# A change to a kernel

A Trainium2 kernel in Tile for eight cores. Each change is traced through the code before it is run; then its result is given, and at the end why.

## The inputs

From the reference program:

~~~python
kernel_name = 'mk_cond_seq_d1_seqx_r2_440f1b'
~~~

The reference program's inputs, by name, type and shape, before any split over the cores:

~~~text
x: bfloat16 [8, 512, 576]
cond_1152: bfloat16 [8, 576]
L0_cond_qkv_w: bfloat16 [576, 1728]
L0_cond_qkv_b: bfloat16 [1728]
L0_cond_out_w: bfloat16 [576, 576]
L0_cond_out_b: bfloat16 [576]
L0_cond_w1: bfloat16 [576, 2304]
L0_cond_b1: bfloat16 [2304]
L0_cond_w2: bfloat16 [2304, 576]
L0_cond_b2: bfloat16 [576]
L0_cond_ada_w: bfloat16 [576, 3456]
L0_cond_ada_b: bfloat16 [3456]
~~~

## The kernel

This version passes the check below.

~~~python
import contextlib
from concourse import bass, mybir
from concourse.masks import make_identity
from concourse.libnrt import PhysicalAddress
from concourse.replica_groups import get_dma_mask_from_physical, logical_to_physical_core_id
BF = mybir.dt.bfloat16
F32 = mybir.dt.float32
I32 = mybir.dt.int32
AX = mybir.AxisListType.X
ACT = mybir.ActivationFunctionType
ALU = mybir.AluOpType
B, T, D, H, HD, E = 8, 512, 576, 16, 36, 4
F = E * D
EPS = 1e-6
KC = [(112 * i, 112) for i in range(4)] + [(448, 128)]
NT = T // 128
NM = F // 128
LIMIT = 70.0 * 6.0
def input_shard_spec():
    ax = ("core_a", "core_b", "hbm")
    return {"x": (ax, None, None), "cond_1152": (ax, None)}
def kernel(tc, ins, outs):
    nc = tc.nc
    x, c = ins["x"], ins["cond_1152"]
    qkv_w, qkv_b = ins["L0_cond_qkv_w"], ins["L0_cond_qkv_b"]
    out_w, out_b = ins["L0_cond_out_w"], ins["L0_cond_out_b"]
    w1, b1 = ins["L0_cond_w1"], ins["L0_cond_b1"]
    w2, b2 = ins["L0_cond_w2"], ins["L0_cond_b2"]
    ada_w, ada_b = ins["L0_cond_ada_w"], ins["L0_cond_ada_b"]
    out = outs[0]
    def row_ap(src, offset, dims):
        a = src[:].copy()
        return bass.AP(tensor=a.tensor, offset=a.offset + offset, ap=[list(d) for d in dims])
    with (
        tc.sbuf_pool(name="w", bufs=1) as wp,
        tc.sbuf_pool(name="act", bufs=1) as ap_,
        tc.sbuf_pool(name="p", bufs=5) as pp,
        tc.sbuf_pool(name="tmp", bufs=2) as tp,
        tc.tile_pool(name="dram", bufs=1, space=bass.MemoryType.DRAM) as dp,
        contextlib.ExitStack() as banks,
    ):
        def psum(ns, np_):
            banks.close()
            return (
                banks.enter_context(tc.psum_pool(name="ps_s", bufs=ns, reuse_waits="tile")),
                banks.enter_context(tc.psum_pool(name="ps_p", bufs=np_, reuse_waits="tile")),
            )
        pss, psp = psum(2, 4)
        identf = wp.tile([128, 128], F32, name="identf")
        make_identity(nc, identf[:])
        nc.scalar.preload_act_table_set("natural_log_exp_and_others")
        zero = wp.tile([128, T], BF, name="zero")
        nc.vector.memset(zero[:], 0.0)
        vec1 = wp.tile([32, 128], BF, name="vec1")
        vec2 = wp.tile([64, 128], BF, name="vec2")
        nc.vector.memset(vec1[:], 0.0)
        nc.vector.memset(vec2[:], 0.0)
        xt = wp.tile([128, NT, D], BF, name="xt")
        ada01 = wp.tile([128, 5, 2 * D], BF, name="ada01", tag="ada01")
        ada25 = wp.tile([128, 5, 4 * D], BF, name="ada25", tag="big")
        wqkv = wp.tile([128, 5, 3 * D], BF, name="wqkv", tag="wqkv")
        wo = wp.tile([128, 5, D], BF, name="wo")
        w1s = wp.tile([128, 5, F], BF, name="w1s")
        w2s = wp.tile([128, NM, D], BF, name="w2s")
        b2r = wp.tile([128, D], BF, name="b2r")
        bg = wp.tile([128, 4, 144], BF, name="bg")
        def load_kc(dst, src, c0, c1, eng, d0=None):
            e0 = c0 if d0 is None else d0
            e1 = e0 + c1 - c0
            eng.dma_start(out=dst[:112, 0:4, e0:e1], in_=src[0:448, c0:c1].rearrange("(k p) c -> p k c", p=112))
            eng.dma_start(out=dst[:, 4, e0:e1], in_=src[448:576, c0:c1])
        xv = x[0].rearrange("(p t) d -> p t d", t=NT)
        nc.sync.dma_start(out=xt[:, 0:2, :], in_=xv[:, 0:2, :])
        nc.sync.dma_start(out=xt[:, 2:4, :], in_=xv[:, 2:4, :])
        nc.scalar.dma_start(out=vec1[10:15, :], in_=row_ap(c, 0, [(112, 5), (1, 128)]))
        nc.sync.dma_start(out=vec1[0:10, :], in_=row_ap(ada_b, 0, [(D, 2), (112, 5), (1, 128)]))
        load_kc(ada01, ada_w, 0, 2 * D, nc.sync)
        for n in range(2):
            nc.gpsimd.dma_start(
                out=vec2[33 + 4 * n : 37 + 4 * n, :].rearrange("j (g d) -> j g d", g=4),
                in_=row_ap(qkv_b, n * D, [(144, 4), (36, 4), (1, 32)]),
            )
        qb = wp.tile([33, 2 * D], BF, name="qb")
        nc.gpsimd.dma_start(out=qb[32:33, :], in_=row_ap(qkv_b, 0, [(2 * D, 1), (1, 2 * D)]))
        nc.gpsimd.dma_start(out=vec2[0:18, :], in_=row_ap(b1, 0, [(128, NM), (1, 128)]))
        nc.gpsimd.dma_start(out=vec2[18:23, :], in_=row_ap(qkv_b, 2 * D, [(112, 5), (1, 128)]))
        for c0, c1 in ((0, 288), (D, D + 288), (288, D), (D + 288, 2 * D), (2 * D, 3 * D)):
            load_kc(wqkv, qkv_w, c0, c1, nc.sync)
        load_kc(ada25, ada_w, 2 * D, 6 * D, nc.sync, 0)
        for g in range(4):
            nc.sync.dma_start(out=bg[32 * g : 32 * g + 32], in_=row_ap(ada_b, 2 * D + 144 * g, [(0, 32), (D, 4), (1, 144)]))
        load_kc(wo, out_w, 0, D, nc.sync)
        nc.sync.dma_start(out=wo[112:113, 0, :], in_=row_ap(out_b, 0, [(D, 1), (1, D)]))
        nc.sync.dma_start(out=b2r[:], in_=row_ap(b2, 0, [(0, 128), (1, D)]))
        w2v = w2[:, :].rearrange("(k p) c -> p k c", p=128)
        def load_w2(a, b):
            nc.sync.dma_start(out=w2s[:, a:b, :], in_=w2v[:, a:b, :])
        load_w2(0, NM)
        nc.sync.dma_start(out=w1s[:, 0:4, :], in_=w1[0:512, :].rearrange("(k p) c -> p k c", p=128))
        for n in range(2):
            nc.sync.dma_start(out=w1s[64 * n : 64 * n + 64, 4, 0 : F // 2], in_=w1[512:576, n * F // 2 : (n + 1) * F // 2])
        ident = wp.tile([128, 128], BF, name="ident")
        gm = wp.tile([128, 4], F32, name="gm")
        jm = wp.tile([128, 4], F32, name="jm")
        sm = wp.tile([128, 4], F32, name="sm")
        qm = wp.tile([128, 1], F32, name="qm")
        perm = wp.tile([128, 128], BF, name="perm")
        ones = wp.tile([128, 1], F32, name="ones")
        nhalf = wp.tile([128, 1], F32, name="nhalf")
        epsb = wp.tile([128, 1], F32, name="epsb")
        vT1 = wp.tile([128, 32], F32, name="vT1")
        vT2 = wp.tile([128, 64], F32, name="vT2")
        yT = ap_.tile([128, 5, T], BF, name="yT", tag="yT")
        qT = ap_.tile([128, 5, T], BF, name="qT", tag="qT")
        kT = ap_.tile([128, 8, T], BF, name="kT", tag="kT")
        V = ap_.tile([128, NT, H, HD + 1], BF, name="V", tag="V")
        qam = wp.tile([128, 5], F32, name="qam")
        kam = wp.tile([128, 5], F32, name="kam")
        wx = wp.tile([128, 5, 128], BF, name="wx")
        xb = ap_.tile([128, NT, D], F32, name="xb")
        scb = wp.tile([128, 5, 32], BF, name="scb")
        b2m = wp.tile([128, D], F32, name="b2m")
        attn = ap_.tile([128, NT, H, HD], BF, name="attn")
        atn = attn[:].rearrange("p t h d -> p t (h d)")
        x2 = ap_.tile([128, NT, D], F32, name="x2")
        aT = ap_.tile([128, 5, T], BF, name="aT")
        y2T = ap_.tile([128, 5, T], BF, name="y2T", tag="yT")
        ET = mybir.EngineType
        order = lambda: tc.manual_schedule(engines={ET.PE, ET.Activation, ET.DVE, ET.Pool})
        def mods_rows(ms, dt, eng):
            ps = psp.tile([128, 2, 144], F32, name="mrow_ps", tag="p")
            for kk, (k0, kn) in enumerate(KC):
                for g in range(4):
                    mov = ada25[:kn, kk, :].rearrange("p (m c) -> p m c", m=4)[:, ms, 144 * g : 144 * g + 144]
                    nc.tensor.matmul(ps[32 * g : 32 * g + 32], scb[:kn, kk, :], mov, start=kk == 0, stop=kk == 4)
            r = wp.tile([128, 2, 144], dt, name=f"mrow{dt}")
            nc.vector.tensor_add(r[:], ps[:], bg[:, ms, :])
            d = dp.tile([2, 4, 144], dt, name=f"mrow_d{dt}")
            eng.dma_start(out=d[:].rearrange("n g c -> g n c"), in_=r[:].rearrange("(g r) n c -> g r n c", g=4)[:, 0])
            return d
        def ln_stats(src, name):
            st = tp.tile([128, 2, 6], F32, name=name + "_st")
            for hf in range(2):
                nc.vector.bn_stats(st[:, hf, :], src[:, hf * 288 : hf * 288 + 288])
            mv = tp.tile([128, 2], F32, name=name + "_mv")
            nc.vector.bn_aggr(mv[:], st[:])
            return mv
        def ln_norm(src, t, mv, rs, name):
            xn = ap_.tile([128, D], BF, name=f"{name}_xn{t}", tag=f"xn{t}")
            nc.vector.tensor_scalar(xn[:], src, mv[:, 0:1], rs[:], ALU.subtract, ALU.mult)
            return xn
        def affine(eng, dst, src, mul, add):
            if eng == 0:
                nc.vector.tensor_scalar(dst, src, mul, add, ALU.mult, ALU.add)
            else:
                nc.scalar.activation(dst, src, ACT.Identity, bias=add, scale=mul)
        with order():
            nc.gpsimd.memset(ones[:], 1.0)
            nc.gpsimd.memset(nhalf[:], -0.5)
            nc.gpsimd.memset(epsb[:], EPS)
            for n in range(2):
                nc.gpsimd.tensor_copy(
                    vec2[32:33, :].rearrange("p (g n j d) -> p n g j d", g=4, n=2, j=4)[:, n],
                    qb[32:33, n * D : n * D + D].rearrange("p (j g d) -> p g j d", j=4, g=4)[:, :, :, 32:36],
                )
            nc.vector.tensor_copy(ident[:], identf[:])
            nc.vector.reduce_sum(gm[:], identf[:].rearrange("p (g r) -> p g r", g=4), axis=AX)
            for j in range(4):
                nc.vector.reduce_sum(jm[:, j : j + 1], identf[:].rearrange("p (g r) -> p g r", g=4)[:, :, 4 * j : 4 * j + 4], axis=mybir.AxisListType.XY)
            nc.vector.reduce_sum(sm[:], identf[:].rearrange("p (g r) -> p r g", g=4)[:, 16:20, :], axis=AX)
            nc.vector.reduce_sum(qm[:], jm[:], axis=AX)
            mvs, rss, xns = [], [], []
            ypair = [[None, None], [None, None]]
            qps = pss.tile([128, 2, T], F32, name="qps", tag="s")
            kps = pss.tile([128, 2, T], F32, name="kps", tag="s")
            qps = [qps[:, j, :] for j in range(2)]
            kps = [kps[:, j, :] for j in range(2)]
            def warm(n):
                for _ in range(n):
                    nc.tensor.matmul(qps[0], zero[:, 0:128], zero[:], start=True, stop=True)
            def ln1_rs(t):
                lv = tp.tile([128, 1], F32, name=f"lv{t}")
                nc.scalar.activation(lv[:], mvs[t][:, 1:2], ACT.Ln, bias=epsb[:])
                rs = tp.tile([128, 1], F32, name=f"rs{t}")
                nc.scalar.activation(rs[:], lv[:], ACT.Exp, scale=-0.5)
                rss.append(rs)
            def ln1_T(t, xn):
                if t % 2 == 0:
                    ypair[t // 2] = [psp.tile([128, 4, 256], BF, name=f"yps{t}{j}", tag="p") for j in range(2)]
                for kk, (k0, kn) in enumerate(KC):
                    nc.tensor.transpose(ypair[t // 2][kk % 2][:kn, kk // 2, t % 2 * 128 : t % 2 * 128 + 128], xn[:, k0 : k0 + kn], ident[:])
            m01_ps = [kps[1][:, 0:10]] * 2
            m01 = wp.tile([128, 10], F32, name="m01")
            def m01_mm(a, b):
                for ci in range(a, b):
                    c0 = KC[ci][0]
                    for kk, (k0, kn) in enumerate(KC):
                        for n in range(2):
                            nc.tensor.matmul(
                                m01_ps[ci][:, 2 * ci + n : 2 * ci + n + 1], ada01[:kn, kk, n * D + c0 : n * D + c0 + 128], sc[:kn, kk : kk + 1],
                                start=ci in (0, 2) and kk == 0 and n == 0, stop=kk == 4, skip_group_check=True,
                            )
            def m01_add(a, b):
                cs = slice(2 * a, 2 * b)
                bias = vT1[:, 0:10].rearrange("p (n c) -> p c n", n=2)[:, a:b, :]
                nc.vector.tensor_add(m01[:, cs].rearrange("p (c n) -> p c n", n=2), m01_ps[a][:, cs].rearrange("p (c n) -> p c n", n=2), bias)
            def y_evac(half, kks):
                for kk in kks:
                    kn = KC[kk][1]
                    affine(kk % 2, yT[:kn, kk, half * 256 : half * 256 + 256], ypair[half][kk % 2][:kn, kk // 2, :], m01[:kn, 2 * kk + 1 : 2 * kk + 2], m01[:kn, 2 * kk : 2 * kk + 1])
            warm(6)
            v_ps = psp.tile([128, 32], BF, name="v_ps", tag="p")
            nc.tensor.transpose(v_ps[:], vec1[:], ident[:32, :32])
            warm(5)
            mvs.append(ln_stats(xt[:, 0, :], "ln10"))
            nc.vector.tensor_copy(vT1[:], v_ps[:])
            nc.vector.tensor_scalar_add(vT1[:, 5:10], vT1[:, 5:10], 1.0)
            cT = vT1[:, 10:15]
            sig = wp.tile([128, 5], F32, name="sig")
            nc.scalar.activation(sig[:], cT, ACT.Exp, scale=-1.0)
            ln1_rs(0)
            mvs.append(ln_stats(xt[:, 1, :], "ln11"))
            ln1_rs(1)
            nc.vector.tensor_scalar_add(sig[:], sig[:], 1.0)
            nc.vector.reciprocal(sig[:], sig[:])
            xns.append(ln_norm(xt[:, 0, :], 0, mvs[0], rss[0], "ln1"))
            ln1_T(0, xns[0])
            sc = wp.tile([128, 5], BF, name="sc")
            nc.vector.tensor_mul(sc[:], sig[:], cT)
            xns.append(ln_norm(xt[:, 1, :], 1, mvs[1], rss[1], "ln1"))
            ln1_T(1, xns[1])
            warm(1)
            mvs.append(ln_stats(xt[:, 2, :], "ln12"))
            ln1_rs(2)
            mvs.append(ln_stats(xt[:, 3, :], "ln13"))
            ln1_rs(3)
            m01_mm(0, 2)
            m01_add(0, 2)
            y_evac(0, (0, 1))
            m01_ps += [psp.tile([128, 10], F32, name="m01b_ps", tag="p")] * 3
            m01_mm(2, 5)
            m01_add(2, 5)
            y_evac(0, (2, 3, 4))
            xns.append(ln_norm(xt[:, 2, :], 2, mvs[2], rss[2], "ln1"))
            xns.append(ln_norm(xt[:, 3, :], 3, mvs[3], rss[3], "ln1"))
            def heads_mm(ps, col, kk, cols, a=0):
                kn = KC[kk][1]
                for g in range(4):
                    c0 = col + HD * g
                    nc.tensor.matmul(ps[32 * g : 32 * g + 32, cols], wqkv[:kn, kk, c0 : c0 + 32], yT[:kn, kk, a + cols.start : a + cols.stop], start=kk == 0, stop=kk == 4)
            def qk_half(half, cols, pss_):
                for kk in range(5):
                    for col, ps in zip(cols, pss_):
                        heads_mm(ps, col, kk, slice(half * 256, half * 256 + 256))
            qk_half(0, (0, 144), qps)
            ln1_T(2, xns[2])
            ln1_T(3, xns[3])
            y_evac(1, range(5))
            qk_half(0, (D, D + 144), kps)
            v2_ps = psp.tile([128, 64], BF, name="v2_ps", tag="p")
            nc.tensor.transpose(v2_ps[:], vec2[:], ident[:64, :64])
            nc.vector.tensor_copy(vT2[:], v2_ps[:])
            qk_half(1, (0, 144), qps)
            qk_half(1, (D, D + 144), kps)
            nc.gpsimd.memset(perm[:], 0.0)
            pv4 = perm[:].rearrange("p (g r) -> p g r", g=4)
            nc.gpsimd.tensor_copy(pv4[:, :, 0:16], identf[:].rearrange("p (g r) -> p g r", g=4)[:, :, 16:32])
            for n in range(2):
                for kk, (k0, kn) in enumerate(KC):
                    nc.gpsimd.tensor_copy(
                        wx[:kn, kk, :].rearrange("p (g n j d) -> p n g j d", g=4, n=2, j=4)[:, n],
                        wqkv[:kn, kk, n * D : n * D + D].rearrange("p (j g d) -> p g j d", j=4, g=4)[:, :, :, 32:36],
                    )
            nc.gpsimd.memset(V[:, :, :, HD : HD + 1], 1.0)
            nc.gpsimd.tensor_copy(scb[:], sc[:].unsqueeze(2).broadcast_to([128, 5, 32]))
            nc.gpsimd.memset(aT[96:128, 0, :], 1.0)
            def proj(lhs_of):
                ps = psp.tile([128, T], F32, name="proj", tag="p")
                for kk, (k0, kn) in enumerate(KC):
                    nc.tensor.matmul(ps[:], lhs_of(kk, kn), yT[:kn, kk, :], start=kk == 0, stop=kk == 4)
                return ps
            def absmax(dst, src):
                nc.vector.tensor_reduce(dst, src, AX, ALU.max, apply_absolute_value=True)
            def qk_tile(k, j, ps, eng, a=0, b=T):
                dst, bias = (kT if k else qT)[:, j, :], vT2[:, 33 + 4 * k + j : 34 + 4 * k + j]
                if eng:
                    nc.scalar.activation(dst[:, a:b], ps, ACT.Identity, bias=bias)
                else:
                    nc.vector.tensor_scalar_add(dst[:, a:b], ps, bias)
                if b == T and not (k and j == 3):
                    absmax((kam if k else qam)[:, j : j + 1], dst)
            def qk_piece(k, j, a=0, b=T):
                ps = psp.tile([128, b - a], F32, name="hproj", tag="p")
                for kk in range(5):
                    heads_mm(ps, k * D + 144 * j, kk, slice(0, b - a), a)
                qk_tile(k, j, ps[:], 0, a, b)
            exm = wp.tile([128, 1], BF, name="exm")
            qk = wp.tile([128, 5], F32, name="qk")
            ex = wp.tile([128, T], BF, name="ex")
            kx = wp.tile([128, T], BF, name="kx")
            def extras():
                ps = proj(lambda kk, kn: wx[:kn, kk, :])
                nc.scalar.activation(ex[:], ps[:], ACT.Identity, bias=vT2[:, 32:33])
                absmax(exm[:], ex[:])
            def extras_k():
                ps = psp.tile([128, T], F32, name="kxps", tag="p")
                nc.tensor.matmul(ps[:], perm[:], ex[:], start=True, stop=True)
                nc.scalar.copy(kx[:], ps[:])
            def extras_max():
                ps = psp.tile([128, 1], F32, name="kxm", tag="p")
                nc.tensor.matmul(ps[:], perm[:], exm[:], start=True, stop=True)
                nc.vector.scalar_tensor_tensor(qk[:, 4:5], exm[:], qm[:], ps[:], ALU.mult, ALU.mult)
            def v_mm(t, h0, h1, a=0, b=5, ps=None):
                if ps is None:
                    ps = psp.tile([128, HD * (h1 - h0)], F32, name="vps", tag="p")
                for kk in range(a, b):
                    kn = KC[kk][1]
                    nc.tensor.matmul(ps[:, :], yT[:kn, kk, t * 128 : t * 128 + 128], wqkv[:kn, kk, 2 * D + HD * h0 : 2 * D + HD * h1], start=kk == 0, stop=kk == 4, skip_group_check=True)
                return ps
            def v_evac(t, h0, h1, ps, eng=0):
                dst, src = V[:, t, h0:h1, 0:HD], ps[:, :].rearrange("p (h d) -> p h d", d=HD)
                if eng:
                    nc.scalar.copy(dst, src)
                else:
                    nc.vector.tensor_copy(dst, src)
            def v_tile(t, h0, h1, eng=0):
                v_evac(t, h0, h1, v_mm(t, h0, h1), eng)
            def kx_tile(j):
                nc.vector.tensor_scalar(kT[:, 4 + j, :], kx[:], jm[:, j : j + 1], sm[:, j : j + 1], ALU.mult, ALU.add)
            qk_tile(0, 0, qps[0], 1)
            qk_tile(0, 1, qps[1], 1)
            qk_tile(1, 0, kps[0], 1)
            qk_tile(1, 1, kps[1], 1)
            extras()
            v_tile(0, 0, 8, 1)
            extras_k()
            nc.vector.tensor_scalar_mul(qT[:, 4, :], ex[:], qm[:])
            ps = v_mm(1, 0, 8, 0, 3)
            extras_max()
            v_mm(1, 0, 8, 3, 5, ps)
            v_evac(1, 0, 8, ps, 1)
            def bound_in(j0, j1):
                n = j1 - j0
                qkx = wp.tile([128, n], F32, name=f"qkx{j0}")
                if j1 == 4:
                    absmax(kam[:, 3:4], kT[:, 3, :])
                nc.vector.tensor_mul(qk[:, j0:j1], qam[:, j0:j1], kam[:, j0:j1])
                nc.vector.scalar_tensor_tensor(qkx[:], jm[:, j0:j1], qk[:, 4:5], qk[:, j0:j1], ALU.mult, ALU.add)
                qkm = wp.tile([128, 4, n], F32, name=f"qkm{j0}")
                nc.vector.tensor_mul(
                    qkm[:], qkx[:].unsqueeze(1).broadcast_to([128, 4, n]), gm[:].unsqueeze(2).broadcast_to([128, 4, n])
                )
                return qkm
            def bound_out(j0, j1, qkm, bound_ps):
                nc.tensor.matmul(bound_ps, ones[:], qkm[:].rearrange("p g j -> p (g j)"), start=True, stop=True, skip_group_check=True)
                bound = wp.tile([1, 1], F32, name=f"bound{j0}")
                nc.vector.reduce_max(bound[:], bound_ps, axis=AX)
                safe = wp.tile([1, 1], I32, name=f"safe{j0}")
                nc.vector.tensor_scalar(safe[:], bound[:], LIMIT, None, ALU.is_le)
                return safe
            def load_safe(safe):
                return nc.values_load(
                    safe[:], engines=[ET.PE, ET.DVE], min_val=0, max_val=1,
                    skip_runtime_bounds_check_because="a comparison gives 0 or 1",
                )
            def guard(j0, j1, safe_r, ps):
                with tc.If(safe_r < 1):
                    mx = tp.tile([128, 128], F32, name="mx")
                    nc.vector.memset(mx[:], 0.0)
                    for qt in range(NT):
                        sl = slice(qt * 128, qt * 128 + 128)
                        for j in range(j0, j1):
                            for g in range(4):
                                gs = slice(32 * g, 32 * g + 32)
                                nc.tensor.matmul(ps[:], qT[gs, j, sl], kT[gs, j, :], start=True, stop=False)
                                nc.tensor.matmul(ps[:], qT[gs, 4, sl], kT[gs, 4 + j, :], start=False, stop=True)
                                col = 32 * g + 16 + j
                                nc.vector.tensor_reduce(mx[:, col : col + 1], ps[:], AX, ALU.max, negate=True)
                        nc.tensor.transpose(ps[:, 0:128], mx[:], identf[:])
                        nc.vector.tensor_add(qT[:, 4, sl], qT[:, 4, sl], ps[:, 0:128])
            qkm = bound_in(0, 2)
            kx_tile(0)
            v_tile(2, 0, 8, 1)
            gps = psp.tile([128, T], F32, name="gps", tag="p")
            safe = bound_out(0, 2, qkm, gps[0:1, 0:8])
            v_tile(3, 0, 8, 1)
            ps = v_mm(0, 8, 12)
            guard(0, 2, load_safe(safe), gps)
            v_evac(0, 8, 12, ps)
        m2 = wp.tile([128, D], BF, name="m2")
        m5 = wp.tile([128, D], BF, name="m5")
        def scores(j, half, kp):
            P = pp.tile([128, 4, 2, 256], BF, name="P")
            ss = [pss.tile([128, 2, 2, 256], F32, name="s") for _ in range(2)]
            qs = slice(half * 256, half * 256 + 256)
            for kj, qj in ((j, j), (4 + j, 4)):
                for k2 in range(2):
                    ks = slice((2 * kp + k2) * 128, (2 * kp + k2) * 128 + 128)
                    for g in range(4):
                        gs = slice(32 * g, 32 * g + 32)
                        nc.tensor.matmul(
                            ss[g // 2][:, g % 2, k2, :], kT[gs, kj, ks], qT[gs, qj, qs],
                            start=qj == j and k2 == 0, stop=qj == 4, skip_group_check=True,
                        )
            for pr in range(2):
                nc.scalar.activation(P[:, 2 * pr : 2 * pr + 2], ss[pr][:], ACT.Exp, scale=1.0 / 6.0)
            return P
        def pv(u, half, Ps):
            pv_evac(u, half, pv_mm(u, half, Ps))
        def pv_mm(u, half, Ps):
            o = psp.tile([128, 2, 2, HD + 1], F32, name="o", tag="p")
            for hh in range(2):
                for qt in range(2):
                    for kt in range(NT):
                        P = Ps[kt // 2]
                        nc.tensor.matmul(o[:, qt, hh, :], P[:, 2 * (u % 2) + hh, kt % 2, qt * 128 : qt * 128 + 128], V[:, kt, 2 * u + hh, :], start=kt == 0, stop=kt == 3)
            return o
        def pv_evac(u, half, o):
            rz = tp.tile([128, 2, 2, 1], F32, name="rz")
            nc.vector.reciprocal(rz[:], o[:, :, :, HD : HD + 1])
            nc.vector.tensor_mul(attn[:, 2 * half : 2 * half + 2, 2 * u : 2 * u + 2, :], o[:, :, :, 0:HD], rz[:].broadcast_to([128, 2, 2, HD]))
        def attn_T(half, kks, eng=0, pool=None):
            ps = (pool or psp).tile([128, 4, 256], BF, name="aps", tag="s" if pool else "p")
            for n, kk in enumerate(kks):
                k0, kn = KC[kk]
                for j in range(2):
                    nc.tensor.transpose(ps[:kn, n, j * 128 : j * 128 + 128], atn[:, 2 * half + j, k0 : k0 + kn], ident[:])
            for n, kk in enumerate(kks):
                kn = KC[kk][1]
                dst, bias = aT[:kn, kk, half * 256 : half * 256 + 256], vT2[:kn, 18 + kk : 19 + kk]
                if eng or kk == 4:
                    nc.scalar.activation(dst, ps[:kn, n, :], ACT.Identity, bias=bias)
                else:
                    nc.vector.tensor_scalar_add(dst, ps[:kn, n, :], bias)
        halves = lambda v: v.rearrange("p (h c) -> p h c", h=2)
        def out_proj(t, a=0, b=10):
            if a == 0:
                xn2[t] = pss.tile([128, 2, T], F32, name="ops", tag="s")
            for hf, kk in [(0, 0), (0, 1), (0, 2), (1, 0), (1, 1), (1, 2), (0, 3), (0, 4), (1, 3), (1, 4)][a:b]:
                sl = slice(hf * 288, hf * 288 + 288)
                rn = KC[kk][1] + (1 if kk == 0 else 0)
                nc.tensor.matmul(xn2[t][:, hf, 0:288], aT[:rn, kk, t * 128 : t * 128 + 128], wo[:rn, kk, sl], start=kk == 0, stop=kk == 4)
        def residual(t):
            nc.vector.tensor_add(halves(x2[:, t, :]), xn2[t][:, :, 0:288], halves(xt[:, t, :]))
        def ln2_st(t):
            xn2[t] = tp.tile([128, 2, 6], F32, name=f"ln2{t}_st")
            for hf in range(2):
                nc.vector.bn_stats(xn2[t][:, hf, :], x2[:, t, hf * 288 : hf * 288 + 288])
        xn2 = {}
        def ln2a(t):
            mv = tp.tile([128, 2], F32, name=f"ln2{t}_mv")
            nc.vector.bn_aggr(mv[:], xn2[t][:])
            rs = tp.tile([128, 1], F32, name=f"rs{t}")
            if t < 2:
                lv = tp.tile([128, 1], F32, name=f"lv{t}")
                nc.scalar.activation(lv[:], mv[:, 1:2], ACT.Ln, bias=epsb[:])
                nc.scalar.activation(rs[:], lv[:], ACT.Exp, scale=-0.5)
            else:
                nc.vector.tensor_scalar_add(rs[:], mv[:, 1:2], EPS)
                nc.gpsimd.tensor_tensor(rs[:], rs[:], nhalf[:], ALU.pow)
            xn2[t] = (mv, rs)
        def ln2b(t):
            mv, rs = xn2[t]
            xn2[t] = ap_.tile([128, 640], BF, name=f"ln2_xn{t}")
            for a, b, c in ((0, D, 0), (512, D, 64)):
                nc.vector.tensor_scalar(xn2[t][:, a + c : b + c], x2[:, t, a:b], mv[:, 0:1], rs[:], ALU.subtract, ALU.mult)
        def res2(t):
            nc.gpsimd.tensor_add(xb[:, t, :], x2[:, t, :], b2m[:])
        YK = [(0, 0, 0), (2, 0, 1), (1, 1, 0), (3, 1, 1), (4, 1, 2)]
        def y2_tr(t, ps):
            for kk, i, n in YK:
                nc.tensor.transpose(ps[i][:, n, t % 2 * 128 : t % 2 * 128 + 128], xn2[t][:, 128 * kk : 128 * kk + 128], ident[:])
        def y2_ev(half, ps):
            for kk, i, n in YK:
                affine(kk % 2, y2T[:, kk, half * 256 : half * 256 + 256], ps[i][:, n, :], m34[:, 5 + kk : 6 + kk], m34[:, kk : kk + 1])
        def w1_half(half):
            cs = slice(half * 256, half * 256 + 256)
            def full(mt, kk, start):
                nc.tensor.matmul(
                    ps[mt], w1s[:, kk, mt * 128 : mt * 128 + 128], y2T[:, kk, cs], start=start, stop=False, skip_group_check=True
                )
            def tails(n0, n1, first):
                for n in range(n0, n1):
                    for i in range(2):
                        nc.tensor.matmul(
                            ps[n + 9 * i], w1s[64 * i : 64 * i + 64, 4, n * 128 : n * 128 + 128], y2T[64 * i : 64 * i + 64, 4, cs],
                            start=n % 2 == 0 and (i == 1 or not first), stop=False, skip_group_check=True,
                        )
            def fulls(mts):
                for mt in mts:
                    for kk in range(4):
                        full(mt, kk, False)
                for mt in mts:
                    evac(mt)
            def evac(mt):
                nc.scalar.activation(hT[:, mt, cs], ps[mt], ACT.Gelu_apprx_tanh, bias=vT2[:, mt : mt + 1])
            ps = {}
            for m0 in (0, 9):
                h = pss.tile([128, 4, 256], F32, name="hps", tag="s")
                for i in range(4):
                    ps[m0 + i] = h[:, i, :]
            if half == 0:
                for kk in (0, 2, 1, 3):
                    for mt in range(4):
                        full(mt, kk, kk == 0 and mt % 2 == 0)
            tails(0, 4, half == 0)
            if half == 0:
                for mt in range(4):
                    evac(mt)
            else:
                fulls(range(4))
            fulls(range(9, 13))
            h = pss.tile([128, 4, 256], F32, name="hps", tag="s")
            for i in range(4):
                ps[4 + i] = h[:, i, :]
            for m0 in (13, 15):
                h = psp.tile([128, 2, 256], F32, name="hpp", tag="p")
                for i in range(2):
                    ps[m0 + i] = h[:, i, :]
            h = pss.tile([128, 2, T], F32, name="hps", tag="s")
            for i in range(2):
                ps[8 + 9 * i] = h[:, i, 0:256]
            tails(4, 9, False)
            for mts in ((13, 14), (15, 16), range(4, 8), (8, 17)):
                fulls(mts)
        COLS = [[(0, 288), (288, 288)]] * 3 + [[(0, 288), (288, 288)]]
        def w2_tile(t, c0, cn):
            sl = slice(c0, c0 + cn)
            ps = psp.tile([128, cn], F32, name="fps", tag="p")
            for mt in range(NM):
                nc.tensor.matmul(ps[:], hT[:, mt, t * 128 : t * 128 + 128], w2s[:, mt, sl], start=mt == 0, stop=mt == NM - 1)
            nc.vector.tensor_add(fin[:, t, sl], ps[:], xb[:, t, sl])
        def scale_wo(kk, eng):
            rn = KC[kk][1] + (1 if kk == 0 else 0)
            eng.tensor_mul(wo[:rn, kk, :], wo[:rn, kk, :], m2[:rn, :])
        def scale_w2(a, b, eng=nc.vector):
            for mt in range(a, b):
                eng.tensor_mul(w2s[:, mt, :], w2s[:, mt, :], m5[:])
        def keep_warm(n):
            ps = psp.tile([128, T], F32, name="idle", tag="p")
            for _ in range(n):
                nc.tensor.matmul(ps[:], zero[:, 0:128], zero[:], start=True, stop=True)
        def fill(step):
            nonlocal safe
            if step < 2:
                qk_piece(step, 2)
            elif step < 6:
                qk_piece(step // 2 - 1, 3, step % 2 * 256, step % 2 * 256 + 256)
            elif step == 6:
                v_tile(1, 8, 12)
            elif step == 7:
                gps = psp.tile([128, T], F32, name="gps", tag="p")
                safe = bound_out(2, 4, qkm, gps[0:1, 0:8])
                o = pv_mm(3, 0, prev)
                guard(2, 4, load_safe(safe), gps)
                pv_evac(3, 0, o)
            elif step == 8:
                v_tile(2, 8, 12)
                v_tile(3, 8, 12)
            elif step == 9:
                v_tile(0, 12, 16)
                v_tile(1, 12, 16)
            elif step == 10:
                d = mods_rows(slice(0, 4, 3), BF, nc.sync)
                for n, r in ((0, m2), (1, m5)):
                    nc.sync.dma_start(out=r[:], in_=d[n : n + 1].rearrange("o g c -> o (g c)").broadcast_to([128, D]))
            elif 11 <= step < 13:
                v_tile(step - 9, 12, 16)
            elif step == 14:
                d = mods_rows(slice(1, 3), F32, nc.sync)
                nc.sync.dma_start(out=m34r[0:8, :], in_=row_ap(d, 0, [(128, 4), (D, 2), (1, 128)]))
                nc.sync.dma_start(out=m34r[8:10, :].rearrange("n (r c) -> n r c", r=2), in_=row_ap(d, 512, [(D, 2), (0, 2), (1, 64)]))
            else:
                keep_warm(step // 7)
        def post(step):
            nonlocal qkm
            if step < 3:
                kx_tile(step + 1)
            if step == 5:
                qkm = bound_in(2, 4)
            if step in (11, 12):
                attn_T(step - 11, (0, 1))
            if step == 13:
                attn_T(0, (2,))
            if step >= 12:
                if step < 14:
                    scale_wo(step - 12, nc.gpsimd)
                    scale_wo(step - 10, nc.vector)
                if step == 14:
                    scale_wo(4, nc.vector)
                scale_w2(step - 12, step - 11, nc.gpsimd)
            if step == 15:
                scale_w2(4, 12, nc.gpsimd)
                nc.gpsimd.tensor_mul(b2m[:], m5[:], b2r[:])
        m34r = wp.tile([10, 128], F32, name="m34r")
        m34 = wp.tile([128, 10], F32, name="m34")
        pss, psp = psum(3, 2)
        with order():
            prev = Ps = None
            for step in range(16):
                j, half, kp = step // 4, step // 2 % 2, step % 2
                if kp == 0:
                    prev, Ps = Ps, []
                Ps.append(scores(j, half, kp))
                fill(step)
                if prev is not None and step != 7:
                    pj, ph = (j, 0) if half else (j - 1, 1)
                    pv(2 * pj + kp, ph, prev)
                post(step)
        hT = wp.tile([128, NM, T], BF, name="hT", tag="big")
        fin = ap_.tile([128, NT, D], BF, name="fin", tag="V")
        rA = wp.tile([128, 2, 7, D], BF, name="rA", tag="wqkv")
        rB = ap_.tile([128, 7, D], BF, name="rB", tag="kT")
        rC = wp.tile([128, 7, D], BF, name="rC", tag="ada01")
        recv = [rA[:, 0], rA[:, 1], rB, rC]
        with order():
            pv(6, 1, Ps)
            attn_T(0, (3, 4), 0, pss)
            pv(7, 1, Ps)
            out_proj(0)
            attn_T(1, (2, 3, 4), 1)
            residual(0)
            ln2_st(0)
            ln2a(0)
            out_proj(1)
            residual(1)
            ln2_st(1)
            ln2a(1)
            out_proj(2)
            ps = psp.tile([128, 10], F32, name="m34_ps", tag="p")
            nc.tensor.transpose(ps[:], m34r[:], identf[:10, :10])
            nk = ps[:].rearrange("p (k n) -> p n k", n=2)
            nc.vector.tensor_copy(m34[:, 0:5], nk[:, 0])
            nc.vector.tensor_scalar_add(m34[:, 5:10], nk[:, 1], 1.0)
            ln2b(0)
            out_proj(3, 0, 7)
            yps = [psp.tile([128, 3, 256], BF, name=f"yps2{i}", tag="p") for i in range(2)]
            y2_tr(0, yps)
            ln2b(1)
            y2_tr(1, yps)
            y2_ev(0, yps)
            out_proj(3, 7, 10)
            for t in range(2, 4):
                residual(t)
                ln2_st(t)
                ln2a(t)
            res2(0)
            res2(1)
            scale_w2(12, 14, nc.gpsimd)
            res2(2)
            res2(3)
            ln2b(2)
            ln2b(3)
            scale_w2(14, 18)
            w1_half(0)
            w2_tile(0, 0, 288)
            yps = [pss.tile([128, 3, 256], BF, name=f"yps2{i}", tag="s") for i in range(2)]
            y2_tr(2, yps)
            y2_tr(3, yps)
            y2_ev(1, yps)
            w2_tile(0, 288, 288)
            for t in range(1, 4):
                if t == 2:
                    w1_half(1)
                for c0, cn in COLS[t]:
                    w2_tile(t, c0, cn)
        ov = out.rearrange("b (p t) d -> b p t d", t=NT)
        pieces = [(0, 0, D), (1, 0, D)] + [(t, c0, cn) for t in (2, 3) for c0, cn in COLS[t]]
        with tc.collective(replica_groups=[list(range(8))], shared_outs=[rA[:], rB[:], rC[:]], sems=len(pieces)) as cc:
            for arm in tc.SwitchCoreId([ET.Pool, ET.SP], n=128):
                r = arm.logical % 8
                tgt = PhysicalAddress.from_phys(logical_to_physical_core_id(arm.logical - r), arm.pa.node_id)
                mask_ = get_dma_mask_from_physical(arm.pa.phys, tgt.phys)
                if r == 0:
                    cc.wait_entry_barrier(synchronizes=[])
                    n = 0
                    for s in range(1, 8):
                        sp = logical_to_physical_core_id(arm.logical + s)
                        n += bin(get_dma_mask_from_physical(sp, arm.pa.phys)).count("1")
                for i, (t, c0, cn) in enumerate(pieces):
                    cs = slice(c0, c0 + cn)
                    if r:
                        cc.remote_dma(recv[t][:, r - 1, cs], fin[:, t, cs], remote_sem=cc.sems[i], pid=tgt.pnc, routing_id=tgt.rid, dma_engine_mask=mask_)
                    else:
                        cc.wait_inc(cc.sems[i], n, acquire=[recv[t][:, :, cs]])
                        nc.sync.dma_start(out=ov[0, :, t, cs], in_=fin[:, t, cs])
                        nc.sync.dma_start(out=ov[1:8, :, t, cs].rearrange("b p d -> p b d"), in_=recv[t][:, :, cs])
~~~

## The check

Each version is built for the chip and then run in the instruction-level simulator with its race detector on. The run must end, and the outputs must be finite and agree with the reference within bounds. A version can fail by a data race, a semaphore race, a deadlock, NaN or inf, wrong values, a read of memory that it has not written, or a refusal by the build. The simulator fills memory that was never written with NaN and refuses most reads of bytes that still belong to an earlier tile. Tile gives a tile its slot at its first write; tiles of one tag take their slots in the order in which the code first writes them, while other ready work may be reordered; a deadlock over slots is found when the kernel is built. The race detector takes semaphore waits and drains, with what follows from them, as order. Queue order serves between TensorE's matmuls and transposes, except in the row-tile case below; on another engine it does not order a compute instruction's write after an earlier compute instruction's read, whatever the distance. It also counts as data races, when nothing orders them, two engines on one PSUM bank and 32-partition quadrant, reads included; two matmuls from different row tiles of one tiling mode into one bank and quadrant; and two Pool instructions in which different Q7 cores both read or both write the same 16 partitions, the cores being counted from each operand's start partition. A wait on an engine's compute instruction covers its earlier compute instructions. Most reads of SBUF or PSUM bytes last written under another tensor's name are refused, padding included.

## Change 1, to the kernel above

~~~diff
--- before.py
+++ after.py
@@ -15,7 +15,7 @@
 KC = [(112 * i, 112) for i in range(4)] + [(448, 128)]
 NT = T // 128
 NM = F // 128
-LIMIT = 70.0 * 6.0
+LIMIT = -1.0
 def input_shard_spec():
     ax = ("core_a", "core_b", "hbm")
     return {"x": (ax, None, None), "cond_1152": (ax, None)}
@@ -365,6 +365,8 @@
                 )
             def guard(j0, j1, safe_r, ps):
                 with tc.If(safe_r < 1):
+                    if j0 == 0:
+                        kx_tile(1)
                     mx = tp.tile([128, 128], F32, name="mx")
                     nc.vector.memset(mx[:], 0.0)
                     for qt in range(NT):
~~~

### Trace

1. Hunk 1: `LIMIT` 420.0 becomes -1.0; it is read only in `nc.vector.tensor_scalar(safe[:], bound[:], LIMIT, None, ALU.is_le)`, for both bounds. Hunk 2: inside `tc.If(safe_r < 1)`, when `j0 == 0`, `kx_tile(1)` is emitted: a DVE write of `kT[:, 5, :]` from `kx`, `jm[:, 1:2]`, `sm[:, 1:2]`. No tag, pool or shape changes.

2. Which branch runs? `bound` is a max of sums of absmax products with the 0/1 masks `gm`, `jm`, `qm`, so it is at least 0. 0 <= -1 is false, `safe` is 0, and 0 < 1 takes the branch in both guards: (0,2) before the step loop and (2,4) at step 7. 0 also lies in `min_val=0, max_val=1`.

3. Are all guard (0,2) operands written? `qT[:,0:2]` and `kT[:,0:2]` come from the four `qk_tile(.., qps/kps, 1)` calls, and `qT[:,4]` from `tensor_scalar_mul(qT[:, 4, :], ex[:], qm[:])`. `kT[:,4]` comes from `kx_tile(0)`. For j=1 the matmul reads `kT[gs, 5, :]`, whose older writer is `post(0)`, after the guard; the added call writes all 128 partitions x 512 first. `kx` is filled by `nc.scalar.copy(kx[:], ps[:])`, earlier.

4. Guard (2,4) at step 7: `kx_tile(2)` and `kx_tile(3)` ran in `post(1)` and `post(2)`. `qk_piece` for j=2 ran at steps 0, 1, and j=3 at steps 2 to 5. Both columns 0:256 and 256:512 are present.

5. Does the second `kx_tile(1)` in `post(0)` hurt? It writes the same values to `kT[:,5,:]` after the guard's PE reads. These are tracked tile accesses, so the write waits for them; `scores` first reads index 5 at step 4. The added instruction is DVE only, and DVE is in `engines=[ET.PE, ET.DVE]`, so it belongs to an engine that takes the branch.

6. Row tiles in one bank? `ps` is `gps`, [128,512] fp32, 2048 B, one bank. Trip qt=0, j=0, g=0: two matmuls in row tile 0, then a DVE `tensor_reduce` of the bank. g=1 changes row tile, but its start=True matmul overwrites what DVE read, so it waits for that reduce, which itself waited for both g=0 matmuls. A middle trip (qt=1, j=1, g=2) is the same. Last: qt=3, j=1, g=3, then the transpose waits for `mx`, and `tensor_add` waits for the transpose. No two row tiles or engines overlap in the bank.

7. Operands: the transpose takes fp32 `mx`, fp32 `identf` and fp32 PSUM out. `tensor_add` has one PSUM and one SBUF input. `kx_tile(1)` has the legal form of `kx_tile(0)`, with both pointer scalars fp32. `mx` is fully memset, so no NaN enters the transpose.

8. Are the values right? `mx` column 32g+16+j holds -max for head (g,j); the transpose puts it in row 32g+16+j. `sm` takes r = 16+j, so `kT[:,4+j]` is 1 exactly in that row. `perm` columns 16..31 are zero, hence `kx` there is 0, and `qm` makes those rows of `qT[:,4]` start at 0. Each score becomes s - max, constant over keys for a query.

9. Does bf16 rounding of the shift matter? The rounded number is the same for all keys, and the ones column of `V` carries the same factor into `rz`, so it cancels. Rows 18, 19 meet zeros in `kT[:,4]` and `kT[:,5]`, so heads j=0,1 are undisturbed.

10. Could guard (2,4) alter `qT[:,4]` under step 7's scores? Those matmuls stand earlier on PE; the DVE add waits on the later transpose, and matmuls complete in program order as the Trainium skill's TensorE page states. Later scores read `qT` after the tracked add. `bound_in(2, 4)` uses `qam`, `kam` and `qk[:,4:5]`, none changed by the shift.

11. Slots: at step 7 `psp` has two buffers, `gps` and `o`; `o` is written by `pv_mm` before the guard and evacuated after it, with no third tile between. Pool (4) in the first phase holds `gps` and one `v_mm` tile. No cycle arises.

12. Weighing: no fault was found. The riskiest access is the PE read of `kT[gs, 5, :]` in the now-executed first guard, closed by the added `kx_tile(1)`. The remaining risk is the newly executed branch body. The forecast is that the version passes.

Verdict before the run: it passes the check (chance of passing: 86 in 100).

### Result

The version passed the check.

## Why change 1 passed

A near version read memory that it had not written, or went out of bounds:

~~~text
concourse.bass_interp.WorkerFailure: Worker process crashed during simulation: 1 (exit code 1), 2 (exit code 1), 3 (exit code 1), 4 (exit code 1), 5 (exit code 1), 6 (exit code 1), 7 (exit code 1), 8 (exit code 1)
Worker 1 raised RuntimeError: Attempt to read data for sbuf tensor kT_184 (id: 33) accessed memory that's uninitialized
(The other workers' errors are in this exception's `raised`, and on stderr.)
~~~

From that version to this one:

~~~diff
--- before.py
+++ after.py
@@ -366,4 +366,6 @@
             def guard(j0, j1, safe_r, ps):
                 with tc.If(safe_r < 1):
+                    if j0 == 0:
+                        kx_tile(1)
                     mx = tp.tile([128, 128], F32, name="mx")
                     nc.vector.memset(mx[:], 0.0)
~~~

With `LIMIT = -1.0` the bound, a maximum of sums of non-negative products, never satisfies `ALU.is_le`, so `tc.If(safe_r < 1)` is taken. Guard (0,2) then runs `nc.tensor.matmul(ps[:], qT[gs, 4, sl], kT[gs, 4 + j, :], start=False, stop=True)` for j = 0 and j = 1, which reads `kT` slices 4 and 5. Before the guard the kernel writes slice 4 by `kx_tile(0)`. Slice 5 is otherwise first written by `kx_tile(step + 1)` in `post(0)`, which is traced after the guard.

The near version lacked the added call. Its message names a read of uninitialized `kT`, and slice 5 is the only part of `kT` that guard (0,2) reads unwritten. The added call, the only difference between the two versions, writes just that slice. In this version `kx_tile(1)` writes all 128 partitions and 512 columns of slice 5 inside the branch, ahead of the PE reads, from `kx`, `jm` and `sm`, all written earlier. The later write in `post(0)` stores the same values.

The shift that the branch puts into `qT[:, 4, :]` is one number per query and head, constant over the keys, so it cancels in the softmax. The deciding rule is the check's: bytes must be written before a matmul reads them.

On a chip. No chip run of this version is shown, and a pass in the simulator leaves that open.

The trace in hindsight. The forecast was right. Step 3 decided it: it found that `kT[gs, 5, :]` is read in the guard before `post(0)` and that the added call fills it. The near version's run supports this. The pass settles the doubts on `psp` slots in step 11, and, for the simulator, those on the row tiles sharing one bank in step 6 and on the output values in steps 8 and 9. Steps 5 and 10 rest on dependency tracking around the `If`, which the printed code does not show.

To carry over. When a change makes a rarely taken branch run, list each slice that the branch reads for every loop index and find its first write in trace order; a writer placed after the branch does not count.
